# A change to a kernel

A Trainium2 kernel in raw Bass. Each change is traced through the code before it is run; then its result is given, and at the end why.

## The inputs

From the reference program:

~~~python
kernel_name = 'mk_adj_resnorm_d1_adj_r2_6542ea'
_drawn_inputs = setup_inputs
def setup_inputs(seed: int=0):
    np.random.seed(seed)
    _w = jnp.asarray
    def _rec_inputs():
        import jax
        import jax.numpy as jnp
        _gk = jax.random.key(seed)
        x = -8.776e-05 + 1 * jax.random.normal(jax.random.fold_in(_gk, 1), (10000, 128), jnp.float32)
        _a = jax.random.bernoulli(jax.random.fold_in(_gk, 2), 0.0002, (10000, 10000))
        _a = jnp.logical_or(_a, jnp.eye(10000, dtype=bool))
        _af = _a.astype(jnp.float32)
        _af = _af * jax.random.uniform(jax.random.fold_in(_gk, 3), (10000, 10000), jnp.float32, 0.05, 1)
        adj = _af
        return (x, adj)
    x, adj = _rec_inputs()
    def _L0_gnn_setup():
        import jax, jax.numpy as jnp
        import numpy as np
        N_USER = 10000
        N_ITEM = 10000
        HID = 128
        key = jax.random.key(seed)
        k1, k2, k3, k4, k5, k6, k7 = jax.random.split(key, 7)
        scale = 1.0 / np.sqrt(HID)
        return {'user_feat': jax.random.normal(k1, (N_USER, HID), dtype=jnp.float32), 'item_feat': jax.random.normal(k2, (N_ITEM, HID), dtype=jnp.float32), 'adj': jax.random.uniform(k3, (N_USER, N_ITEM), dtype=jnp.float32), 'W_item': jax.random.uniform(k4, (HID, HID), dtype=jnp.float32, minval=-scale, maxval=scale), 'b_item': jax.random.uniform(k5, (HID,), dtype=jnp.float32, minval=-scale, maxval=scale), 'W_user': jax.random.uniform(k6, (HID, HID), dtype=jnp.float32, minval=-scale, maxval=scale), 'b_user': jax.random.uniform(k7, (HID,), dtype=jnp.float32, minval=-scale, maxval=scale)}
    _L0_gnn_all = _L0_gnn_setup()
    _L0_gnn_in = {k: v for k, v in _L0_gnn_all.items() if k in ('item_feat', 'W_item', 'b_item', 'W_user', 'b_user')}
    del _L0_gnn_all
    return {'x': x, 'adj': adj, 'L0_gnn_item_feat': _L0_gnn_in['item_feat'], 'L0_gnn_W_item': _L0_gnn_in['W_item'], 'L0_gnn_b_item': _L0_gnn_in['b_item'], 'L0_gnn_W_user': _L0_gnn_in['W_user'], 'L0_gnn_b_user': _L0_gnn_in['b_user']}
def setup_inputs(seed=0):
    import zlib
    import numpy as np
    out = dict(_drawn_inputs(seed))
    spreads = {}
    factors = {}
    for name, (base, spread) in spreads.items():
        noise = np.random.default_rng([zlib.crc32(name.encode()), seed]).standard_normal(out[name].shape)
        drawn = base * np.exp(spread * noise) if base else spread * noise
        out[name] = jnp.asarray(drawn.astype(out[name].dtype))
    for name, factor in factors.items():
        out[name] = (out[name] * factor).astype(out[name].dtype)
    return out
~~~

## The kernel

This version passes the check below. Lines that stand in the diff are not repeated here, as marked.

~~~python
from contextlib import ExitStack
import numpy as np
import concourse.bass as bass
from concourse import mybir
from concourse.alu_op_type import AluOpType as ALU
F32 = mybir.dt.float32
F32R = mybir.dt.float32r
ACT = mybir.ActivationFunctionType
USERS, ITEMS, HID, P = 10000, 10000, 128, 128
EPS = 1e-5
GROUPS = 5
GROUP_USERS = USERS // GROUPS
BANK = 512
BANKS = -(-GROUP_USERS // BANK)
WIDTH = [min(BANK, GROUP_USERS - n * BANK) for n in range(BANKS)]
FULL_TILES = ITEMS // P
TAIL = ITEMS - FULL_TILES * P
TAIL_ROWS = 3 * TAIL
# ... lines 19 to 27 stand in the diff
FIRST_GROUP = 0
FIRST_BATCH = 0
assert STEPS % SLOTS == 0 and TAIL_STEP // SLOTS == BLOCKS - 1
BATCH = BANK // HID
H_BATCHES = -(-H_TILES // BATCH)
CHUNK = 4 * BATCH
CHUNKS = -(-H_TILES // CHUNK)
# ... lines 35 to 45 stand in the diff
        def sb(name, shape, dtype=F32):
            return ctx.enter_context(nc.sbuf_tensor(name, shape, dtype))
        def sem(name):
            return ctx.enter_context(nc.semaphore(name))
        raw = sb("raw", [P, SLOTS, GROUP_USERS])
        hi = sb("hi", [P, SLOTS, GROUP_USERS], F32R)
        lo = sb("lo", [P, SLOTS, GROUP_USERS], F32R)
        h_hi = sb("h_hi", [P, H_TILES + 1, HID], F32R)
        h_lo = sb("h_lo", [P, H_TILES + 1, HID], F32R)
        h_tail = sb("h_tail", [TAIL_ROWS, HID], F32R)
        h_sum = sb("h_sum", [P, BATCH * HID])
        res = sb("res", [P, GROUP_USERS])
        stage = sb("stage", [P, 2, CHUNK * P])
        relu = stage[:, 0, 0:GROUP_USERS]
        norm = stage[:, 1, 0:SUBS * HID].rearrange("p (s c) -> p s c", c=HID)
        w_item = sb("w_item", [P, HID])
        w_user = sb("w_user", [P, HID])
# ... lines 63 to 81 stand in the diff
        h_lo_ready = sem("h_lo_ready")
        w_hi_ready = sem("w_hi_ready")
        w_lo_ready = sem("w_lo_ready")
# ... lines 85 to 90 stand in the diff
        y_ready = sem("y_ready")
# ... lines 92 to 140 stand in the diff
            with sp.Fori(4 * (CHUNKS - 2), BLOCKS - 1) as b:
# ... lines 142 to 155 stand in the diff
            pool.dma_start(b_user_col[:, :], b_user).then_inc(biases_loaded, 16)
            pool.memset(ident[:, :], 0.0).then_inc(ident_ready, 1)
            pool.wait_ge(ident_ready, 1)
            pool.affine_select(out=ident[:, :], in_=ident[:, :], compare_op=ALU.not_equal, fill=1.0,
                               base=0, pattern=[[-1, P]], channel_multiplier=1).then_inc(ident_ready, 1)
# ... lines 161 to 187 stand in the diff
                               h_sum[:, 0:tiles * HID], ACT.Copy).then_inc(h_hi_ready, 1)
            def relus(e):
                for n, cols in banks():
# ... lines 191 to 263 stand in the diff
                dve.wait_ge(h_psum_done, q + 1)
                dve.tensor_tensor(h_sum[:, 0:tiles * HID].rearrange("p (t c) -> p t c", c=HID),
                                  aux[:, bank, 0:tiles * HID].rearrange("p (t c) -> p t c", c=HID),
                                  b_item_all[:, :].unsqueeze(1).to_broadcast([P, tiles, HID]),
                                  ALU.add).then_inc(h_sum_ready, 1)
            def subtract_h(q, tiles=BATCH):
                dve.wait_ge(h_hi_ready, q + 1)
                part = (slice(None), bass.ds(q * BATCH, tiles), slice(None))
# ... lines 272 to 306 stand in the diff
                              ALU.subtract).then_inc(w_lo_ready, 1)
            def subtract_block_and_h(b, bank, tiles=BATCH):
                for j in range(SLOTS):
                    if j == 0:
                        add_bias(b + 1, bank, tiles)
                    if j == SLOTS // 2:
                        subtract_h(b + 1, tiles)
                    subtract_step(0, b, j)
            add_bias(FIRST_BATCH, 0)
            subtract_h(FIRST_BATCH)
            with dve.Fori(0, BLOCKS - 2, 2) as b:
                subtract_block_and_h(b, 1)
                subtract_block_and_h(b + 1, 0)
            subtract_block_and_h(BLOCKS - 2, 1, tiles=H_TILES - (H_BATCHES - 1) * BATCH)
            subtract_last_block(0)
            with dve.Fori(1, GROUPS) as g:
# ... lines 323 to 360 stand in the diff
                for t in range(q * BATCH, min((q + 1) * BATCH, H_TILES)):
                    at = (t - chunk * CHUNK) * P
                    done = pe.matmul(aux[:, q % 2, (t % BATCH) * HID:(t % BATCH + 1) * HID],
                                     stage[:, chunk % 2, at:at + P], w_item[:, :], start=True, stop=True)
                done.then_inc(h_psum_done, 1)
# ... lines 366 to 400 stand in the diff
                    for s in range(n * SUBS_PER_BANK, (n + 1) * SUBS_PER_BANK):
                        users, col = SUB_USERS[s], (s % SUBS_PER_BANK) * P
                        done = pe.transpose(aux[0:users, n, col:col + HID], res[:, s * P:s * P + users], ident[:, :])
                    done.then_inc(transposed, 1)
            pe.wait_ge(weights_loaded, 32)
# ... lines 406 to 427 stand in the diff
    from concourse.bass_utils import run_bass_kernel_spmd
    def by_group(a_T):
        rows = a_T.shape[0]
        return np.ascontiguousarray(a_T.reshape(rows, GROUPS, GROUP_USERS).transpose(1, 0, 2)).reshape(
            GROUPS * rows, GROUP_USERS)
    adj_T = np.asarray(adj).T
    tail = adj_T[FULL_TILES * P:]
    item_T = np.zeros((HID, H_TILES * P), np.asarray(L0_gnn_item_feat).dtype)
    item_T[:, :ITEMS] = np.asarray(L0_gnn_item_feat).T
    arrays = {
        "adj_T": by_group(np.concatenate([adj_T, tail, tail])),
        "x_T": by_group(np.ascontiguousarray(np.asarray(x).T)),
        "item_T": item_T,
        "w_item_T": np.ascontiguousarray(np.asarray(L0_gnn_W_item).T),
        "w_user_T": np.ascontiguousarray(np.asarray(L0_gnn_W_user).T),
        "b_item": np.asarray(L0_gnn_b_item),
        "b_user": np.asarray(L0_gnn_b_user).reshape(HID, 1),
    }
    nc = bacc.Bacc("TRN2", target_bir_lowering=False, num_devices=1)
    ins = [nc.dram_tensor(name, a.shape, mybir.dt.from_np(a.dtype), kind="ExternalInput").ap()
           for name, a in arrays.items()]
    out = nc.dram_tensor("out", (USERS, HID), F32, kind="ExternalOutput").ap()
    build(nc, *ins, out)
    result = run_bass_kernel_spmd(nc, [arrays], core_ids=[0])
    return result.results[0]["out"]
~~~

## The check

Each version is built for the chip and then run in the instruction-level simulator with its race detector on. The run must end, and the outputs must be finite and agree with the reference within bounds. A version can fail by a data race, a semaphore race, a deadlock, NaN or inf, wrong values, a read of memory that it has not written, or a refusal by the build. The simulator fills memory that was never written with NaN and refuses most reads of bytes that still belong to an earlier tile.

## Change 1, to the kernel above

~~~diff
--- before.py
+++ after.py
@@ -19,9 +19,10 @@
 LO_ROW = 2 * TAIL
 H_TILES = FULL_TILES + 1
 GROUP_ROWS = FULL_TILES * P + TAIL_ROWS
-TAIL_STEP, X_STEP = FULL_TILES, FULL_TILES + 1
+X_STEP, TAIL_STEP = FULL_TILES, FULL_TILES + 1
 STEPS = FULL_TILES + 2
-COUNTED = STEPS - 1
+SPLIT = STEPS - 1
+MULTIPLIED = STEPS - 2
 SLOTS = 4
 BLOCKS = STEPS // SLOTS
 GROUP_START = 0
@@ -35,11 +36,14 @@
 SUBS = -(-GROUP_USERS // P)
 SUB_USERS = [min(P, GROUP_USERS - s * P) for s in range(SUBS)]
 SUBS_PER_BANK = BANK // P
+HALF_BANKS = BANKS // 2
+HALF_SUBS = SUBS // 2
 STATS_BLOCKS = (2, 3)
-MERGE_BLOCK, VAR_BLOCK, RSTD_BLOCK, SHIFT_BLOCK = 4, 5, 6, 7
+MERGE_BLOCKS = (4, 5)
+RSTD_BLOCKS = (6, 7)
 NORM_BLOCKS = (8, 9)
+WOVEN = 10
 STORE_BLOCK = 11
-WOVEN = 10
 def build(nc, adj_T, x_T, item_T, w_item_T, w_user_T, b_item, b_user, out):
     ctx = ExitStack()
     with ctx:
@@ -63,19 +67,23 @@
         b_item_all = sb("b_item_all", [P, HID])
         b_user_col = sb("b_user_col", [HID, 1])
         ident = sb("ident", [P, P])
+        eps_col = sb("eps_col", [P, 1])
         stats = sb("stats", [P, SUBS, 6])
         moments = sb("moments", [P, SUBS, 2])
         std = sb("std", [P, SUBS])
+        guess = sb("guess", [P, SUBS])
+        check = sb("check", [P, SUBS])
         rstd = sb("rstd", [P, SUBS])
         shift = sb("shift", [P, SUBS])
         acc = ctx.enter_context(nc.psum_tensor("acc", [P, BANKS, BANK], F32))
         aux = ctx.enter_context(nc.psum_tensor("aux", [P, BANKS, BANK], F32))
         weights_loaded = sem("weights_loaded")
         biases_loaded = sem("biases_loaded")
+        item_first_loaded = sem("item_first_loaded")
         item_loaded = [sem(f"item_loaded{i}") for i in range(2)]
         raw_loaded = [sem(f"raw_loaded{j}") for j in range(SLOTS)]
         ident_ready = sem("ident_ready")
-        moments_ready = sem("moments_ready")
+        fills_ready = sem("fills_ready")
         h_psum_done = sem("h_psum_done")
         h_sum_ready = sem("h_sum_ready")
         h_hi_ready = sem("h_hi_ready")
@@ -85,6 +93,9 @@
         tail_stacked = sem("tail_stacked")
         hi_ready = sem("hi_ready")
         lo_ready = sem("lo_ready")
+        tail_hi_ready = sem("tail_hi_ready")
+        tail_lo_ready = sem("tail_lo_ready")
+        x_kept = sem("x_kept")
         step_done = sem("step_done")
         acc_done = sem("acc_done")
         relu_done = sem("relu_done")
@@ -92,49 +103,64 @@
         transposed = sem("transposed")
         stats_taken = sem("stats_taken")
         merged = sem("merged")
-        var_ready = sem("var_ready")
         std_ready = sem("std_ready")
+        guess_ready = sem("guess_ready")
+        check_ready = sem("check_ready")
         rstd_ready = sem("rstd_ready")
         shift_ready = sem("shift_ready")
         normed = sem("normed")
+        normed_too = sem("normed_too")
         out_stored = sem("out_stored")
         block = ctx.enter_context(nc.Block())
         def banks():
             return [(n, slice(n * BANK, n * BANK + WIDTH[n])) for n in range(BANKS)]
         @block.sync
         def _(sp):
-            def load_items(c):
-                lo_tile, hi_tile = c * CHUNK, min((c + 1) * CHUNK, H_TILES)
-                sp.dma_start(stage[:, c % 2, 0:(hi_tile - lo_tile) * P],
-                             item_T[:, lo_tile * P:hi_tile * P]).then_inc(item_loaded[c % 2], 16)
-            def load_step(g, b, j, rows=P, first=False):
-                if not first:
-                    sp.wait_ge(lo_ready, g * STEPS + b * SLOTS + (j - SLOTS + 1))
+            def load_items(c, skip=0):
+                first, end = c * CHUNK + skip, min((c + 1) * CHUNK, H_TILES)
+                sp.dma_start(stage[:, c % 2, skip * P:(end - c * CHUNK) * P],
+                             item_T[:, first * P:end * P]).then_inc(item_loaded[c % 2], 16)
+            def load(g, b, j):
                 row = g * GROUP_ROWS + b * (SLOTS * P) + j * P
-                sp.dma_start(raw[0:rows, j, :], adj_T[bass.ds(row, rows), :]).then_inc(raw_loaded[j], 16)
-            def load_block(g, b, first=False):
+                sp.dma_start(raw[:, j, :], adj_T[bass.ds(row, P), :]).then_inc(raw_loaded[j], 16)
+            def load_start(g):
+                for j in range(SLOTS - 1):
+                    sp.wait_ge(lo_ready, g * SPLIT + (j - SLOTS + 2))
+                    if j == SLOTS - 2:
+                        sp.wait_ge(x_kept, g)
+                    load(g, GROUP_START, j)
+                sp.wait_ge(tail_lo_ready, g * BANKS)
+                load(g, GROUP_START, SLOTS - 1)
+            def load_block(g, b):
                 for j in range(SLOTS):
-                    load_step(g, b, j, first=first)
+                    sp.wait_ge(lo_ready, g * SPLIT + b * SLOTS + (j - SLOTS + 1))
+                    load(g, b, j)
             def load_last_block(g):
-                b = BLOCKS - 1
                 for j in range(SLOTS - 2):
-                    load_step(g, b, j)
-                load_step(g, b, SLOTS - 2, rows=TAIL_ROWS)
-                sp.wait_ge(lo_ready, g * STEPS + (X_STEP - SLOTS + 1))
-                sp.dma_start(raw[:, SLOTS - 1, :], x_T[bass.ds(g * P, P), :]).then_inc(raw_loaded[SLOTS - 1], 16)
-            def store(e):
-                sp.wait_ge(normed, e + 1)
-                whole = SUBS - 1
-                rows = out[bass.ds(e * GROUP_USERS, whole * P), :].rearrange("(s p) c -> p s c", p=P)
-                sp.dma_start(rows, norm[:, 0:whole, :]).then_inc(out_stored, 16)
-                sp.dma_start(out[bass.ds(e * GROUP_USERS + whole * P, SUB_USERS[whole]), :],
-                             norm[0:SUB_USERS[whole], whole, :]).then_inc(out_stored, 16)
-            load_items(0)
-            load_block(0, 0, first=True)
+                    sp.wait_ge(lo_ready, g * SPLIT + ((BLOCKS - 1) * SLOTS + j - SLOTS + 1))
+                    load(g, BLOCKS - 1, j)
+                sp.wait_ge(lo_ready, g * SPLIT + (X_STEP - SLOTS + 1))
+                sp.dma_start(raw[:, SLOTS - 2, :], x_T[bass.ds(g * P, P), :]).then_inc(raw_loaded[SLOTS - 2], 16)
+                sp.wait_ge(lo_ready, g * SPLIT + (TAIL_STEP - SLOTS + 1))
+                sp.dma_start(raw[0:TAIL_ROWS, SLOTS - 1, :],
+                             adj_T[bass.ds(g * GROUP_ROWS + FULL_TILES * P, TAIL_ROWS), :]
+                             ).then_inc(raw_loaded[SLOTS - 1], 16)
+            def store(e, first, end):
+                whole = min(end, SUBS - 1)
+                rows = out[bass.ds(e * GROUP_USERS + first * P, (whole - first) * P), :]
+                sp.dma_start(rows.rearrange("(s p) c -> p s c", p=P), norm[:, first:whole, :]
+                             ).then_inc(out_stored, 16)
+                if whole < end:
+                    sp.dma_start(out[bass.ds(e * GROUP_USERS + whole * P, SUB_USERS[whole]), :],
+                                 norm[0:SUB_USERS[whole], whole, :]).then_inc(out_stored, 16)
+            sp.dma_start(stage[:, 0, 0:BATCH * P], item_T[:, 0:BATCH * P]).then_inc(item_first_loaded, 16)
+            load(FIRST_GROUP, 0, 0)
+            load_items(0, skip=BATCH)
+            for j in range(1, SLOTS):
+                load(FIRST_GROUP, 0, j)
             load_items(1)
             for c in range(2, CHUNKS):
-                start = 1 if c == 2 else 4 * (c - 2)
-                with sp.Fori(start, 4 * (c - 1)) as b:
+                with sp.Fori(1 if c == 2 else 4 * (c - 2), 4 * (c - 1)) as b:
                     load_block(0, b)
                 sp.wait_ge(h_psum_done, 4 * (c - 1))
                 load_items(c)
@@ -142,14 +168,20 @@
                 load_block(0, b)
             load_last_block(0)
             with sp.Fori(1, GROUPS) as g:
-                with sp.Fori(0, STORE_BLOCK) as b:
+                load_start(g)
+                with sp.Fori(1, STORE_BLOCK) as b:
                     load_block(g, b)
-                store(g - 1)
+                sp.wait_ge(normed, g * 2)
+                store(g - 1, 0, SUBS)
                 with sp.Fori(STORE_BLOCK, BLOCKS - 1) as b:
                     load_block(g, b)
                 load_last_block(g)
-            store(GROUPS - 1)
-            sp.wait_ge(out_stored, 32 * GROUPS)
+            e = GROUPS - 1
+            for half in range(2):
+                sp.wait_ge(normed, e * 2 + half + 1)
+                sp.wait_ge(normed_too, half + 1)
+                store(e, half * HALF_SUBS, (half + 1) * HALF_SUBS)
+            sp.wait_ge(out_stored, 32 * e + 16 * 3)
         @block.gpsimd
         def _(pool):
             pool.dma_start(b_item_all[:, :], b_item.partition_broadcast(P)).then_inc(biases_loaded, 16)
@@ -161,27 +193,32 @@
             pool.wait_ge(h_lo_ready, H_BATCHES)
             for row, part in ((0, h_hi), (TAIL, h_lo), (2 * TAIL, h_hi)):
                 pool.dma_start(h_tail[row:row + TAIL, :], part[0:TAIL, FULL_TILES, :]).then_inc(tail_stacked, 16)
+            def add_residual(e):
+                for n, cols in banks():
+                    pool.wait_ge(relu_done, e * BANKS + n + 1)
+                    pool.tensor_tensor(res[:, cols], relu[:, cols], res[:, cols], ALU.add).then_inc(y_ready, 1)
+            with pool.Fori(0, GROUPS) as e:
+                add_residual(e)
         @block.scalar
         def _(act):
-            def round_step(g, b, j, rows=P, first=False):
+            def round_tile(g, b, j):
                 act.wait_ge(raw_loaded[j], g * (16 * BLOCKS) + b * 16 + 16)
-                if b is not GROUP_START:
-                    act.wait_ge(step_done, g * COUNTED + b * SLOTS + (j - SLOTS + 1))
-                elif not first and j < SLOTS - 1:
-                    act.wait_ge(step_done, g * COUNTED + (j - SLOTS + 2))
-                act.activation(hi[0:rows, j, :], raw[0:rows, j, :], ACT.Copy).then_inc(hi_ready, 1)
-            def round_block(g, b, first=False):
-                for j in range(SLOTS):
-                    round_step(g, b, j, first=first)
+                act.activation(hi[:, j, :], raw[:, j, :], ACT.Copy).then_inc(hi_ready, 1)
+            def round_step(g, b, j):
+                act.wait_ge(step_done, g * MULTIPLIED + b * SLOTS + (j - SLOTS + 1))
+                round_tile(g, b, j)
             def round_last_block(g):
-                b = BLOCKS - 1
                 for j in range(SLOTS - 2):
-                    round_step(g, b, j)
-                round_step(g, b, SLOTS - 2, rows=TAIL_ROWS)
+                    round_step(g, BLOCKS - 1, j)
+                act.wait_ge(step_done, g * MULTIPLIED + (X_STEP - SLOTS + 1))
+                act.wait_ge(raw_loaded[SLOTS - 2], g * (16 * BLOCKS) + 16 * BLOCKS)
+                act.activation(hi[:, SLOTS - 2, :], raw[:, SLOTS - 2, :], ACT.Copy).then_inc(hi_ready, 1)
+                act.activation(res[:, :], raw[:, SLOTS - 2, :], ACT.Copy).then_inc(x_kept, 1)
+                act.wait_ge(step_done, g * MULTIPLIED + (TAIL_STEP - SLOTS + 1))
                 act.wait_ge(raw_loaded[SLOTS - 1], g * (16 * BLOCKS) + 16 * BLOCKS)
-                act.wait_ge(step_done, g * COUNTED + (X_STEP - SLOTS + 1))
-                act.activation(res[:, :], raw[:, SLOTS - 1, :], ACT.Copy)
-                round_step(g, b, SLOTS - 1)
+                for n, cols in banks():
+                    act.activation(hi[0:TAIL_ROWS, SLOTS - 1, cols], raw[0:TAIL_ROWS, SLOTS - 1, cols],
+                                   ACT.Copy).then_inc(tail_hi_ready, 1)
             def round_h(q, tiles=BATCH):
                 act.wait_ge(h_sum_ready, q + 1)
                 act.activation(h_hi[:, bass.ds(q * BATCH, tiles), :].rearrange("p t c -> p (t c)"),
@@ -191,73 +228,78 @@
                     act.wait_ge(acc_done, e * BANKS + n + 1)
                     act.activation(relu[:, cols], acc[:, n, 0:WIDTH[n]], ACT.Relu,
                                    bias=b_user_col[:, 0:1]).then_inc(relu_done, 1)
-            def take_root(e):
-                act.wait_ge(var_ready, e + 1)
-                act.activation(std[:, :], rstd[:, :], ACT.Sqrt).then_inc(std_ready, 1)
-            def normalise(e, subs):
-                if subs[0] == 0:
-                    act.wait_ge(shift_ready, e + 1)
-                    act.wait_ge(out_stored, 32 * e)
-                for s in subs:
-                    n, users = s // SUBS_PER_BANK, SUB_USERS[s]
-                    col = (s % SUBS_PER_BANK) * P
+            def take_root(e, half):
+                act.wait_ge(merged, e * 2 + half + 1)
+                subs = slice(half * HALF_SUBS, (half + 1) * HALF_SUBS)
+                act.activation(std[:, subs], moments[:, subs, 1], ACT.Sqrt, bias=eps_col[:, 0:1]
+                               ).then_inc(std_ready, 1)
+            def normalise(e, half, of_banks=HALF_BANKS):
+                if half == 0:
+                    act.wait_ge(out_stored, e * 32)
+                act.wait_ge(shift_ready, e * 2 + half + 1)
+                for s in range(half * HALF_SUBS, half * HALF_SUBS + of_banks * SUBS_PER_BANK):
+                    n, users, col = s // SUBS_PER_BANK, SUB_USERS[s], (s % SUBS_PER_BANK) * P
                     done = act.activation(norm[0:users, s, :], aux[0:users, n, col:col + HID], ACT.Identity,
                                           bias=shift[0:users, s:s + 1], scale=rstd[0:users, s:s + 1])
-                if s == SUBS - 1:
-                    done.then_inc(normed, 1)
+                done.then_inc(normed, 1)
             act.dma_start(w_item[:, :], w_item_T).then_inc(weights_loaded, 16)
             act.dma_start(w_user[:, :], w_user_T).then_inc(weights_loaded, 16)
             act.preload_act_table(ACT.Sqrt)
             act.wait_ge(weights_loaded, 32)
             act.wait_ge(biases_loaded, 32)
             act.activation(h_hi[:, H_TILES, :], w_user[:, :], ACT.Copy).then_inc(w_hi_ready, 1)
-            def round_block_and_h(b, first=False, tiles=BATCH):
+            def round_block_and_h(b, round_one=round_step, tiles=BATCH):
                 for j in range(SLOTS):
                     if j == SLOTS // 2:
                         round_h(b + 1, tiles)
-                    round_step(0, b, j, first=first)
+                    round_one(0, b, j)
             round_h(0)
-            round_block_and_h(0, first=True)
+            round_block_and_h(0, round_one=round_tile)
             with act.Fori(1, BLOCKS - 2) as b:
                 round_block_and_h(b)
             round_block_and_h(BLOCKS - 2, tiles=H_TILES - (H_BATCHES - 1) * BATCH)
             round_last_block(0)
+            act.wait_ge(fills_ready, 2)
             with act.Fori(1, GROUPS) as g:
                 e = g - 1
-                for b in range(WOVEN):
+                for j in range(SLOTS - 2):
+                    act.wait_ge(step_done, g * MULTIPLIED + (j - SLOTS + 3))
+                    round_tile(g, GROUP_START, j)
+                relus(e)
+                for j in range(SLOTS - 2, SLOTS):
+                    round_tile(g, GROUP_START, j)
+                for b in range(1, WOVEN):
                     for j in range(SLOTS):
-                        if b == 0 and j == SLOTS - 1:
-                            relus(e)
-                        if b == VAR_BLOCK and j == SLOTS // 2:
-                            take_root(e)
+                        if b in MERGE_BLOCKS and j == SLOTS // 2:
+                            take_root(e, MERGE_BLOCKS.index(b))
                         if b in NORM_BLOCKS and j == 0:
-                            half = NORM_BLOCKS.index(b)
-                            normalise(e, range(half * SUBS // 2, (half + 1) * SUBS // 2))
+                            normalise(e, NORM_BLOCKS.index(b))
                         round_step(g, b, j)
                 with act.Fori(WOVEN, BLOCKS - 1) as b:
-                    round_block(g, b)
+                    for j in range(SLOTS):
+                        round_step(g, b, j)
                 round_last_block(g)
-            relus(GROUPS - 1)
-            take_root(GROUPS - 1)
-            normalise(GROUPS - 1, range(SUBS))
+            e = GROUPS - 1
+            relus(e)
+            take_root(e, 0)
+            take_root(e, 1)
+            normalise(e, 0, of_banks=1)
+            normalise(e, 1, of_banks=1)
         @block.vector
         def _(dve):
             def subtract_step(g, b, j):
-                dve.wait_ge(hi_ready, g * STEPS + b * SLOTS + (j + 1))
+                dve.wait_ge(hi_ready, g * SPLIT + b * SLOTS + (j + 1))
                 dve.tensor_tensor(lo[:, j, :], raw[:, j, :], hi[:, j, :].bitcast(F32),
                                   ALU.subtract).then_inc(lo_ready, 1)
-            def subtract_block(g, b):
-                for j in range(SLOTS):
-                    subtract_step(g, b, j)
             def subtract_last_block(g):
-                b = BLOCKS - 1
-                for j in range(SLOTS - 2):
-                    subtract_step(g, b, j)
-                dve.wait_ge(hi_ready, g * STEPS + (TAIL_STEP + 1))
+                for j in range(SLOTS - 1):
+                    subtract_step(g, BLOCKS - 1, j)
                 third = slice(LO_ROW, LO_ROW + TAIL)
-                dve.tensor_tensor(hi[third, SLOTS - 2, :], raw[third, SLOTS - 2, :],
-                                  hi[third, SLOTS - 2, :].bitcast(F32), ALU.subtract).then_inc(lo_ready, 1)
-                subtract_step(g, b, SLOTS - 1)
+                for n, cols in banks():
+                    dve.wait_ge(tail_hi_ready, g * BANKS + n + 1)
+                    dve.tensor_tensor(hi[third, SLOTS - 1, cols], raw[third, SLOTS - 1, cols],
+                                      hi[third, SLOTS - 1, cols].bitcast(F32), ALU.subtract
+                                      ).then_inc(tail_lo_ready, 1)
             def add_bias(q, bank, tiles=BATCH):
                 if q is not FIRST_BATCH:
                     dve.wait_ge(h_lo_ready, q)
@@ -272,35 +314,50 @@
                 dve.tensor_tensor(h_lo[part].rearrange("p t c -> p (t c)"), h_sum[:, 0:tiles * HID],
                                   h_hi[part].rearrange("p t c -> p (t c)").bitcast(F32),
                                   ALU.subtract).then_inc(h_lo_ready, 1)
-            def add_residual(e):
-                for n, cols in banks():
-                    dve.wait_ge(relu_done, e * BANKS + n + 1)
-                    dve.tensor_tensor(res[:, cols], relu[:, cols], res[:, cols], ALU.add).then_inc(y_ready, 1)
-            def take_stats(e, bank_list):
-                for n in bank_list:
+            def take_stats(e, half):
+                for n in range(half * HALF_BANKS, (half + 1) * HALF_BANKS):
                     dve.wait_ge(transposed, e * BANKS + n + 1)
                     for s in range(n * SUBS_PER_BANK, (n + 1) * SUBS_PER_BANK):
                         users, col = SUB_USERS[s], (s % SUBS_PER_BANK) * P
                         done = dve.bn_stats(stats[0:users, s, :], aux[0:users, n, col:col + HID])
                     done.then_inc(stats_taken, 1)
-            def await_stats(e):
-                dve.wait_ge(stats_taken, (e + 1) * BANKS)
-            def merge_stats(e):
-                for s in range(SUBS):
+            def await_stats(e, half):
+                dve.wait_ge(stats_taken, e * BANKS + (half + 1) * HALF_BANKS)
+            def merge_stats(half):
+                for s in range(half * HALF_SUBS, (half + 1) * HALF_SUBS):
                     done = dve.bn_aggr(moments[0:SUB_USERS[s], s, :], stats[0:SUB_USERS[s], s, :])
                 done.then_inc(merged, 1)
-            def guard_variance(e):
-                dve.wait_ge(merged, e + 1)
-                dve.tensor_scalar(rstd[:, :], moments[:, :, 1], EPS, None, ALU.add).then_inc(var_ready, 1)
-            def invert_std(e):
-                dve.wait_ge(std_ready, e + 1)
-                dve.reciprocal(rstd[:, :], std[:, :]).then_inc(rstd_ready, 1)
-            def make_shift(e):
-                dve.wait_ge(rstd_ready, e + 1)
-                dve.scalar_tensor_tensor(out=shift[:, :], in0=moments[:, :, 0], scalar=-1.0, in1=rstd[:, :],
+            def make_scale(e, half, between=lambda i: None):
+                subs, nth = slice(half * HALF_SUBS, (half + 1) * HALF_SUBS), e * 2 + half + 1
+                dve.wait_ge(std_ready, nth)
+                dve.reciprocal(guess[:, subs], std[:, subs]).then_inc(guess_ready, 1)
+                between(0)
+                dve.wait_ge(guess_ready, nth)
+                dve.scalar_tensor_tensor(out=check[:, subs], in0=moments[:, subs, 1], scalar=EPS, in1=guess[:, subs],
+                                         op0=ALU.add, op1=ALU.mult).then_inc(check_ready, 1)
+                dve.wait_ge(check_ready, nth * 3 - 2)
+                dve.tensor_tensor(check[:, subs], check[:, subs], guess[:, subs], ALU.mult).then_inc(check_ready, 1)
+                between(1)
+                dve.wait_ge(check_ready, nth * 3 - 1)
+                dve.tensor_scalar(check[:, subs], check[:, subs], -0.5, 1.5, ALU.mult, ALU.add
+                                  ).then_inc(check_ready, 1)
+                dve.wait_ge(check_ready, nth * 3)
+                dve.tensor_tensor(rstd[:, subs], check[:, subs], guess[:, subs], ALU.mult).then_inc(rstd_ready, 1)
+                between(2)
+                dve.wait_ge(rstd_ready, nth)
+                dve.scalar_tensor_tensor(out=shift[:, subs], in0=moments[:, subs, 0], scalar=-1.0, in1=rstd[:, subs],
                                          op0=ALU.mult, op1=ALU.mult).then_inc(shift_ready, 1)
-            dve.memset(moments[:, :, :], 1.0).then_inc(moments_ready, 1)
-            dve.wait_ge(moments_ready, 1)
+                between(3)
+            def normalise_too(e, half):
+                dve.wait_ge(shift_ready, e * 2 + half + 1)
+                for s in range(half * HALF_SUBS + SUBS_PER_BANK, (half + 1) * HALF_SUBS):
+                    n, users, col = s // SUBS_PER_BANK, SUB_USERS[s], (s % SUBS_PER_BANK) * P
+                    done = dve.tensor_scalar(norm[0:users, s, :], aux[0:users, n, col:col + HID],
+                                             rstd[0:users, s:s + 1], shift[0:users, s:s + 1], ALU.mult, ALU.add)
+                done.then_inc(normed_too, 1)
+            dve.memset(moments[:, :, :], 1.0).then_inc(fills_ready, 1)
+            dve.memset(eps_col[:, :], EPS).then_inc(fills_ready, 1)
+            dve.wait_ge(fills_ready, 2)
             dve.wait_ge(w_hi_ready, 1)
             dve.wait_ge(biases_loaded, 32)
             dve.tensor_tensor(h_lo[:, H_TILES, :], w_user[:, :], h_hi[:, H_TILES, :].bitcast(F32),
@@ -323,38 +380,37 @@
                 e = g - 1
                 for b in range(WOVEN):
                     if b in STATS_BLOCKS:
-                        half = STATS_BLOCKS.index(b)
-                        take_stats(e, range(half * BANKS // 2, (half + 1) * BANKS // 2))
-                    if b == MERGE_BLOCK:
-                        await_stats(e)
-                    if b == VAR_BLOCK:
-                        guard_variance(e)
-                    if b == RSTD_BLOCK:
-                        invert_std(e)
-                    if b == SHIFT_BLOCK:
-                        make_shift(e)
+                        take_stats(e, STATS_BLOCKS.index(b))
+                    if b in MERGE_BLOCKS:
+                        await_stats(e, MERGE_BLOCKS.index(b))
+                        subtract_step(g, b, 0)
+                        merge_stats(MERGE_BLOCKS.index(b))
+                        for j in range(1, SLOTS):
+                            subtract_step(g, b, j)
+                    elif b in RSTD_BLOCKS:
+                        make_scale(e, RSTD_BLOCKS.index(b), between=lambda j: subtract_step(g, b, j))
+                    else:
+                        for j in range(SLOTS):
+                            subtract_step(g, b, j)
+                with dve.Fori(WOVEN, BLOCKS - 1) as b:
                     for j in range(SLOTS):
-                        if b == 0 and j == SLOTS - 1:
-                            add_residual(e)
                         subtract_step(g, b, j)
-                        if b == MERGE_BLOCK and j == 0:
-                            merge_stats(e)
-                with dve.Fori(WOVEN, BLOCKS - 1) as b:
-                    subtract_block(g, b)
                 subtract_last_block(g)
             e = GROUPS - 1
-            add_residual(e)
-            take_stats(e, range(BANKS))
-            await_stats(e)
-            merge_stats(e)
-            guard_variance(e)
-            invert_std(e)
-            make_shift(e)
+            for half in range(2):
+                take_stats(e, half)
+                await_stats(e, half)
+                merge_stats(half)
+                make_scale(e, half)
+            normalise_too(e, 0)
+            normalise_too(e, 1)
         @block.tensor
         def _(pe):
             def multiply_h(q):
                 chunk = q * BATCH // CHUNK
-                if q * BATCH % CHUNK == 0:
+                if q == 0:
+                    pe.wait_ge(item_first_loaded, 16)
+                elif q == 1 or q * BATCH % CHUNK == 0:
                     pe.wait_ge(item_loaded[chunk % 2], 16 * (chunk // 2 + 1))
                 if q >= 2:
                     pe.wait_ge(h_sum_ready, q - 1)
@@ -366,35 +422,33 @@
             def multiply(n, j, weights, moving, start=False, stop=False, rows=P):
                 return pe.matmul(acc[:, n, 0:WIDTH[n]], weights, moving[0:rows, j, n * BANK:n * BANK + WIDTH[n]],
                                  start=start, stop=stop)
+            def multiply_first_step(g):
+                pe.wait_ge(lo_ready, g * SPLIT + 1)
+                for n in range(BANKS):
+                    if g is not FIRST_GROUP:
+                        pe.wait_ge(relu_done, g * BANKS + (n - BANKS + 1))
+                    multiply(n, 0, h_hi[:, 0, :], hi, start=True)
+                    multiply(n, 0, h_lo[:, 0, :], hi)
+                    done = multiply(n, 0, h_hi[:, 0, :], lo)
+                done.then_inc(step_done, 1)
             def multiply_step(g, k):
-                j = k % SLOTS
-                count = g * STEPS + (k + 1)
-                w_hi, w_lo = h_hi[:, k, :], h_lo[:, k, :]
-                if 0 < k < FULL_TILES:
-                    pe.wait_ge(hi_ready, count)
-                    for n in range(BANKS):
-                        multiply(n, j, w_hi, hi)
-                    for n in range(BANKS):
-                        multiply(n, j, w_lo, hi)
-                    pe.wait_ge(lo_ready, count)
-                    for n in range(BANKS):
-                        done = multiply(n, j, w_hi, lo)
-                elif k == TAIL_STEP:
-                    pe.wait_ge(lo_ready, count)
-                    for n in range(BANKS):
-                        done = multiply(n, j, h_tail[:, :], hi, rows=TAIL_ROWS)
-                else:
-                    pe.wait_ge(lo_ready, count)
-                    for n in range(BANKS):
-                        if k == 0 and g is not FIRST_GROUP:
-                            pe.wait_ge(relu_done, g * BANKS + (n - BANKS + 1))
-                        multiply(n, j, w_hi, hi, start=(k == 0))
-                        multiply(n, j, w_lo, hi)
-                        done = multiply(n, j, w_hi, lo, stop=(k == X_STEP))
-                        if k == X_STEP:
-                            done.then_inc(acc_done, 1)
-                if k != X_STEP:
-                    done.then_inc(step_done, 1)
+                pe.wait_ge(hi_ready, g * SPLIT + (k + 1))
+                for n in range(BANKS):
+                    multiply(n, k % SLOTS, h_hi[:, k, :], hi)
+                for n in range(BANKS):
+                    multiply(n, k % SLOTS, h_lo[:, k, :], hi)
+                pe.wait_ge(lo_ready, g * SPLIT + (k + 1))
+                for n in range(BANKS):
+                    done = multiply(n, k % SLOTS, h_hi[:, k, :], lo)
+                done.then_inc(step_done, 1)
+            def multiply_last_steps(g):
+                pe.wait_ge(lo_ready, (g + 1) * SPLIT)
+                for n in range(BANKS):
+                    multiply(n, SLOTS - 2, h_hi[:, H_TILES, :], hi)
+                    multiply(n, SLOTS - 2, h_lo[:, H_TILES, :], hi)
+                    multiply(n, SLOTS - 2, h_hi[:, H_TILES, :], lo)
+                    pe.wait_ge(tail_lo_ready, g * BANKS + n + 1)
+                    multiply(n, SLOTS - 1, h_tail[:, :], hi, rows=TAIL_ROWS, stop=True).then_inc(acc_done, 1)
             def transpose_banks(e):
                 for n in range(BANKS):
                     pe.wait_ge(y_ready, e * BANKS + n + 1)
@@ -406,22 +460,25 @@
             pe.wait_ge(ident_ready, 2)
             multiply_h(0)
             multiply_h(1)
-            for k in range(STEPS):
+            for k in range(FULL_TILES):
                 if k % SLOTS == 0:
                     if k // SLOTS + 2 < H_BATCHES:
                         multiply_h(k // SLOTS + 2)
-                    pe.wait_ge(h_lo_ready, min(k // SLOTS + 1, H_BATCHES))
-                if k == TAIL_STEP:
-                    pe.wait_ge(tail_stacked, 48)
-                if k == X_STEP:
-                    pe.wait_ge(w_lo_ready, 1)
-                multiply_step(FIRST_GROUP, k)
+                    pe.wait_ge(h_lo_ready, k // SLOTS + 1)
+                if k == 0:
+                    multiply_first_step(FIRST_GROUP)
+                else:
+                    multiply_step(FIRST_GROUP, k)
+            pe.wait_ge(w_lo_ready, 1)
+            pe.wait_ge(tail_stacked, 48)
+            multiply_last_steps(FIRST_GROUP)
             with pe.Fori(1, GROUPS) as g:
-                for k in range(STEPS):
+                multiply_first_step(g)
+                for k in range(1, FULL_TILES):
                     if k == SLOTS:
-                        if_first = g - 1
-                        transpose_banks(if_first)
+                        transpose_banks(g - 1)
                     multiply_step(g, k)
+                multiply_last_steps(g)
             transpose_banks(GROUPS - 1)
 def kernel(x, adj, L0_gnn_item_feat, L0_gnn_W_item, L0_gnn_b_item, L0_gnn_W_user, L0_gnn_b_user):
     import concourse.bacc as bacc
~~~

### Trace

1. Hunks in order.
- Constants: `X_STEP` 78, `TAIL_STEP` 79, `SPLIT` 79, `MULTIPLIED` 78. Others: STEPS 80, BLOCKS 20, BANKS 4, SUBS 16, HALF_SUBS 8.
- Buffers: `eps_col`, `guess`, `check`. New semaphores: `item_first_loaded`, `fills_ready`, the tail pair, `x_kept`, `guess_ready`, `check_ready`, `normed_too`.
- sync: split item load, `load_start`, x before tail, two-part final store.
- gpsimd: `add_residual` moves here.
- scalar: new group start, tail rounded per bank, halved roots and normalisation.
- vector: tail subtract per bank, Newton step in `make_scale`, `normalise_too` at the end.
- tensor: steps split into first, middle and last.

2. Constants and space. `TAIL_STEP // SLOTS` = 19 = BLOCKS-1, so the assertion holds. Raw, hi and lo take 96000 bytes, h_hi and h_lo 81920, stage 16384, res 8000, h_sum 2048, h_tail 512. The small ones take about 2.8 KB and the growth is 132. The total is near 207752 against about 212,800, so it fits.

3. Item loads. The first DMA fills `stage[:, 0, 0:512]`; `load_items(0, skip=4)` fills columns 512 to 2047. PE waits `item_first_loaded` at q=0 and `item_loaded[0]` >= 16 at q=1. At q=8 it needs 32. Chunk 2 is issued only after `h_psum_done` >= 4, so no later increment can satisfy the q=1 wait.

4. Raw slots. `load_start(1)`: j=0 waits `lo_ready` >= 77, which is step 76; j=1 waits 78; j=2 waits 79 and `x_kept` >= 1, so both readers of x are done. Slot 3 waits `tail_lo_ready` >= 4, and each of those follows `tail_hi_ready`. Block 1, j=0 waits 79+1, which is step 0 of the group. In the last block X waits 75 (step 74) and the tail waits 76 (step 75). Each slot receives 20 loads per group, so `g * 320` agrees.

5. Can hi or lo be overwritten while PE reads? `step_done` gains 1+77 = 78 per group. Group 1, j=0 waits 77 (step 76), j=1 waits 78 (step 77). Slots 2 and 3 come after `relus(e)`, whose last wait is `acc_done` >= 4. That increment sits on bank 3's tail matmul, the last reader of both slots. A middle trip, g=2, b=5, j=1, waits 156+18, which is step 17. DVE follows `hi_ready`, so lo inherits the order.

6. Tail. ACT writes `hi[0:48, 3, cols]`, DVE rewrites rows 32:48 of the same bank after `tail_hi_ready`, and PE reads after `tail_lo_ready`. All operands of the subtraction start at partition 32. PE waits `lo_ready` >= (g+1)*79 before X and uses weight tile 79, `w_user`. Bank n gets start at step 0 and stop at the tail. The next start waits `relu_done` of that bank, so neither a collision nor a lost partial sum appears.

7. Residual on gpsimd. The operands `relu` and `res` are in SBUF, which this engine may touch. It waits `relu_done`; the ACT copy into `res` stands earlier on the same strict-FIFO queue. Each core stays in its own partitions. Is `res` refilled too early? `res` in group g is written after `step_done` g*78+75, behind the transposes that waited `y_ready`. The same chain reaches `acc_done` before relu is rewritten. This closes.

8. Statistics. At e=0 half 0, `await_stats` needs 2; half 1 needs 4. `moments` rows 80:128 of sub 15 hold 1.0 from the memset, so root and scale read written bytes. ACT waits `fills_ready` >= 2 before using `eps_col`. In `make_scale`, `check_ready` is awaited at 1, 2, 3 for nth=1 and 28, 29, 30 for nth=10. Algebraically rstd = guess*(1.5-0.5*(v+eps)*guess²), the right Newton step. `between(0..3)` performs all four subtractions.

9. Could the weave stall? At block 4, ACT rounds j=0 and 1, then waits `merged`; DVE needs only j=0 before merging. DVE block 2 waits for transposes, which PE reaches after step 3. SP stops before block 11 for `normed` >= 2g, and ACT reaches that before rounding block 9. At the tail, `take_root(e, 1)` waits for half 1's merge, which needs only root 0. No cycle forms.

10. PSUM at the end. ACT normalises banks 0 and 2, DVE banks 1 and 3. DVE stats on half 1 precede `shift_ready` 10, and ACT's bank 0 does not meet them. The scalars in `tensor_scalar` are fp32 `[P, 1]` columns with the input in PSUM, which is legal.

11. Norm buffer. ACT has `act.wait_ge(out_stored, e * 32)` before writing. In the group loop it writes every sub, so this covers all. In the last group, `normalise_too(4, 0)` writes `norm[:, 4:8, :]` from DVE, and its only wait is `shift_ready` >= 9, DVE's own increment. The previous reader is `store(3, 0, SUBS)`, a DMA from `norm[:, 0:15, :]` issued by SP before block 11 of group 4. What tells DVE that this DMA has finished reading?

12. Following the edges: completion is published only through `out_stored`. SP does not wait on it until the very end. ACT waits for 128 in `normalise(4, 0)`, after both `take_root` calls, and DVE waits on nothing ACT increments after that. The last ACT signal DVE takes is `std_ready` 10, from before the wait. `normalise_too(4, 1)` likewise writes subs 12 to 15, sub 15 being read by the second store DMA.

13. Does a later load on the SP queue supply the order? DVE does see, through ACT, `raw_loaded` of loads issued after the store. The Trainium skill's page on DMA bandwidth and descriptors says completion is not FIFO per issuing engine and names the completion semaphore as the ordering a kernel author has. It also says that within one engine's queue a completed later descriptor implies earlier ones have finished reading. With 16 engines used by both transfers, this makes real corruption unlikely, and nine blocks of time separate them. Whether the detector grants that queue edge is not shown.

14. Final store counts: halves issue 1 and 2 DMAs, giving 128+48, and `normed` 9 and 10 with `normed_too` 1 and 2 match.

15. Weighing. The counts, values and capacities close. The one opening is the DVE write of `norm` against the group-3 store's read, with no semaphore path. A detector ordering DMAs by semaphores alone should report a data race; one crediting queue order would let the version pass. The forecast is the data race, with real uncertainty.

Verdict before the run: it fails with a data race (chance of passing: 42 in 100).

### Result

The version passed the check.

## Why change 1 passed

A near version failed with a data race:

~~~text
RaceCondition: Single-core race (core 0)
WRITE(raw) without proper synchronization with prior op READ(raw) which is Activation instruction #103, but this WRITE is only synchronized with Activation instructions through #102. The current op is SDMA packets on HWDGE queue of SP (qSPDynamicHW) engines 0,1,2,3,4,5,6,7,8,9,10,11,12,13,14,15 (#88 on engine 0).
Prior Instruction I-603 : ACT Activation out=[dt.float32@res_set:[[2000, 128], [1, 2000]]] in=[dt.float32@raw_set+4000:[[8000, 128], [1, 2000]], 0, 1, 0] func=ActivationFunctionType.Copy 
[cut]
~~~

From that version to this one (the hunks that bear on the fault; 3 others are left out):

~~~diff
--- before.py
+++ after.py
@@ -96,4 +96,5 @@
         tail_hi_ready = sem("tail_hi_ready")
         tail_lo_ready = sem("tail_lo_ready")
+        x_kept = sem("x_kept")
         step_done = sem("step_done")
         acc_done = sem("acc_done")
@@ -126,4 +127,6 @@
                 for j in range(SLOTS - 1):
                     sp.wait_ge(lo_ready, g * SPLIT + (j - SLOTS + 2))
+                    if j == SLOTS - 2:
+                        sp.wait_ge(x_kept, g)
                     load(g, GROUP_START, j)
                 sp.wait_ge(tail_lo_ready, g * BANKS)
@@ -211,5 +214,5 @@
                 act.wait_ge(raw_loaded[SLOTS - 2], g * (16 * BLOCKS) + 16 * BLOCKS)
                 act.activation(hi[:, SLOTS - 2, :], raw[:, SLOTS - 2, :], ACT.Copy).then_inc(hi_ready, 1)
-                act.activation(res[:, :], raw[:, SLOTS - 2, :], ACT.Copy)
+                act.activation(res[:, :], raw[:, SLOTS - 2, :], ACT.Copy).then_inc(x_kept, 1)
                 act.wait_ge(step_done, g * MULTIPLIED + (TAIL_STEP - SLOTS + 1))
                 act.wait_ge(raw_loaded[SLOTS - 1], g * (16 * BLOCKS) + 16 * BLOCKS)
~~~

The easiest place to break was the refill of `raw` slot 2 at a group start. The X tile now has two ACT readers: the copy into `hi`, which increments `hi_ready`, and after it the copy into `res`. The SP wait on `lo_ready` for j = 2 reaches g·79, which proves DVE's X subtraction and, through `hi_ready`, only the first ACT copy.

The near version's message shows the gap. The READ is the `res_set` activation at `raw_set+4000` (2 × 2000, slot 2), number 103, while the write is synchronised only through 102, likely the `hi` copy. Issue order behind 102 does not prove that 103 has finished reading. The added `.then_inc(x_kept, 1)` and `sp.wait_ge(x_kept, g)` supply that edge. In the old kernel the `res` copy stood before the last `round_step`, so the later `hi_ready` covered it.

DVE's last-group write of `norm` also holds. Group 4 loads issued after `store(3, 0, SUBS)` reach DVE through `raw_loaded` and `hi_ready`. Loads and both stores (128 and 80 partitions) use 16 engines of one SP queue. The DMA skill page says that a later completion there proves earlier reads finished. That the detector credits this is inferred from the pass.

On a chip. No chip run of this version is shown, and a pass in the simulator leaves that open.

The trace in hindsight. Steps 12, 13 and 15 went wrong. Step 12 says "completion is published only through `out_stored`", which is false for reads: a later completion on the same engine and queue also proves them finished. Step 13 found that rule, and the path through `raw_loaded`, but left it as making corruption "unlikely", and step 15 forecast the race.

The printed shapes would have closed it. The stores have slowest dimensions of 128 and 80, the loads of blocks 11 to 18 have 128, so k = 16 for each. DVE passes the `hi_ready` waits for those blocks before `normalise_too`. Only a write over bytes the store reads is at stake, and finished reading is enough for that.

The fault that the trace named is therefore not in the passing version. Step 4 closed the real risk with `x_kept`, correctly, though it did not say that `lo_ready` = 79 misses the `res` copy. Step 5 calls bank 3's tail matmul the last reader of both slots, but it reads only slot 3; slot 2 is last read by the X matmul before it, which the order on PE covers. Step 10 rightly found ACT and DVE on different banks. The other counts recompute correctly.

To carry over. When a tile gains a second reader after the instruction that signals, check that the refill waits on the last reader. For an SBUF write over a DMA's source, check whether a later completed DMA on the same queue and all the same engines already proves the read finished.
